# A change to a kernel

A Trainium2 kernel in raw Bass. Each change is traced through the code before it is run; then its result is given, and at the end why.

## The inputs

From the reference program:

~~~python
kernel_name = 'mk_hybrid_d1_jaxref_r8_d144c7'
~~~

The reference program's inputs, by name, type and shape:

~~~text
L0_attn_a_x: float32 [4, 1024, 128]
L0_attn_a_ln1_w: float32 [128]
L0_attn_a_ln1_b: float32 [128]
L0_attn_a_ln2_w: float32 [128]
L0_attn_a_ln2_b: float32 [128]
L0_attn_a_time_decay: float32 [128]
L0_attn_a_time_first: float32 [128]
L0_attn_a_tmk: float32 [128]
L0_attn_a_tmv: float32 [128]
L0_attn_a_tmr: float32 [128]
L0_attn_a_att_kw: float32 [128, 128]
L0_attn_a_att_vw: float32 [128, 128]
L0_attn_a_att_rw: float32 [128, 128]
L0_attn_a_att_ow: float32 [128, 128]
L0_attn_a_f_tmk: float32 [128]
L0_attn_a_f_tmr: float32 [128]
L0_attn_a_f_kw: float32 [512, 128]
L0_attn_a_f_rw: float32 [128, 128]
L0_attn_a_f_vw: float32 [128, 512]
L0_attn_b_Wq: float32 [128, 128]
L0_attn_b_bq: float32 [128]
L0_attn_b_Wk: float32 [128, 128]
L0_attn_b_bk: float32 [128]
L0_attn_b_Wv: float32 [128, 128]
L0_attn_b_bv: float32 [128]
L0_attn_b_Wo: float32 [128, 128]
L0_attn_b_bo: float32 [128]
L0_attn_b_gamma: float32 [128]
L0_attn_b_beta: float32 [128]
L0_attn_b_rel_bias: float32 [16, 32, 32]
L0_ffn_gate: float32 [128, 8]
L0_ffn_W1: float32 [8, 128, 256]
L0_ffn_b1: float32 [8, 256]
L0_ffn_W2: float32 [8, 256, 128]
L0_ffn_b2: float32 [8, 128]
~~~

## The kernel

This version passes the check below. Parts that the changes do not touch are left out, as marked.

~~~python
from contextlib import ExitStack
import numpy as np
import concourse.bass as bass
from concourse import mybir
F32 = mybir.dt.float32
BF16 = mybir.dt.bfloat16
F32R = mybir.dt.float32r
ALU = mybir.AluOpType
ACT = mybir.ActivationFunctionType
AX = mybir.AxisListType
P = 128
B, T, C = 4, 1024, 128
N = B * T
CH = 512
NCH = N // CH
NBLK = N // P
FB = 4
E, HB = 8, 2
# ... lines 19 to 21 left out
SW = 17
# ... lines 23 to 47 left out
class Steps:
    def __init__(self, sem, names):
        self.sem, self.names = sem, names
    def start(self, eng):
        eng.sem_inc(self.sem, len(self.names))
    def at(self, name, it):
        return it * len(self.names) + (self.names.index(name) + 1)
    def wait(self, eng, name, it):
        eng.wait_ge(self.sem, self.at(name, it))
def build(nc, x, w, out):
    with ExitStack() as ctx:
        def sb(name, shape, dt=F32):
            return ctx.enter_context(nc.sbuf_tensor(name, shape, dt))
        def sem(name):
            return ctx.enter_context(nc.semaphore(name))
        bank = [ctx.enter_context(nc.psum_tensor(f"bank{i}", [P, CH], F32)) for i in range(3)]
        psum_pair = [ctx.enter_context(nc.psum_tensor(f"pair{i}", [P, 2, CH], F32)) for i in range(2)]
        bank += [psum_pair[0][:, 0, :], psum_pair[0][:, 1, :], psum_pair[1][:, 0, :], psum_pair[1][:, 1, :]]
        bank.append(ctx.enter_context(nc.psum_tensor("bank7", [P, CH], F32)))
        bank = [b if i in (3, 4, 5, 6) else b[:, :] for i, b in enumerate(bank)]
        X = sb("X", [P, N])
        H = sb("H", [P, B * (T + 1) + CH + 1])
        centre = sb("centre", [P, P])
        mean_at = sb("mean_at", [P, 31 + NCH])
        parts_at = sb("parts_at", [P, 2])
        ident = sb("ident", [P, P])
        ident16 = sb("ident16", [P, P], BF16)
        pick = sb("pick", [P, NBLK], BF16)
        pick_e = sb("pick_e", [P, E], BF16)
        tie = sb("tie", [P, E])
        mask = sb("mask", [P, CH])
        mask_t = sb("mask_t", [P, P], BF16)
        vecs = sb("vecs", [P, 15])
# ... lines 81 to 89 stand in the diff
        ln_scratch = sb("ln_scratch", [P, 4, CH])
        with ExitStack() as room:
            HG_HI, HG_LO = (room.enter_context(nc.sbuf_tensor(name, [P, 4, HB, CH], F32R))
                            for name in ("gated_hi", "gated_lo"))
        XC = sb("XC", [P, N])
        XP = sb("XP", [P, N])
        with ExitStack() as room:
            w1_hi, w1_lo = (room.enter_context(nc.sbuf_tensor(name, [P, E, HB * P], F32R))
                            for name in ("w1_hi", "w1_lo"))
            w2_hi, w2_lo = (room.enter_context(nc.sbuf_tensor(name, [P, E, HB, P], F32R))
# ... lines 100 to 102 left out
        OPERANDS = 4 * E * HB * P + 2 * (N + CH)
        ARENA = 30 * 1024
        arena = sb("arena", [P, ARENA])
        used = [0]
        def cut(*dims, dt=F32):
            n = int(np.prod(dims))
# ... lines 109 to 111 left out
            assert used[0] <= ARENA, used
# ... lines 113 to 120 left out
        progs = {k: [] for k in ("pe", "dve", "act", "pool", "sp")}
        def vec(i):
            return vecs[:, i:i + 1]
        def col(t, a, n=CH):
            return t[:, bass.ds(a, n)]
        s_x = [sem(f"x_batch{i}_loaded") for i in range(B)]
# ... lines 127 to 133 stand in the diff
        n_const = 16 * len(consts)
        waits_met = {e.engine: sem(f"waits_met_{n}") for n, e in (("dve", nc.vector), ("pool", nc.gpsimd))}
        def apart(e):
            e.sem_inc(waits_met[e.engine], 1)
        def load_sp(sp):
            for c in range(4):
                sp.dma_start(X[:, c * T:(c + 1) * T], x[:, c * T:(c + 1) * T]).then_inc(s_x[c], 16)
            for dst, src in consts:
                sp.dma_start(dst, src).then_inc(s_const, 16)
        def load_act(act):
            for dst, src in first_consts:
                act.dma_start(dst, src).then_inc(s_first, 16)
# ... lines 146 to 157 stand in the diff
        def layer_norm(tag, src, keep_first, double, affine, shifted, pe_first, dve_first, wait_src=None):
            cent = sem(f"{tag}_centred")
            copied = sem(f"{tag}_copied")
            squared = sem(f"{tag}_squared")
# ... lines 162 to 175 stand in the diff
                pe_first(e)
                for c in range(NCH + 1):
                    if c < NCH:
                        if c >= 2:
                            e.wait_ge(copied, c - 1)
                        if wait_src:
                            wait_src(e, c)
                        e.matmul(bank[c % 2], centre[:, :], src[:, c * CH:(c + 1) * CH],
                                 start=True, stop=True).then_inc(cent, 1)
                    if c >= 1:
                        e.wait_ge(squared, c)
                        for g in range(4):
                            m = e.matmul(PV[32 * g:32 * g + 32], mean_at[:, NCH - c:NCH - c + 32],
                                         SQ[(c - 1) % 2][:, g * P:(g + 1) * P], start=(c == 1), stop=(c == NCH),
                                         skip_group_check=True)
# ... lines 191 to 197 stand in the diff
                        for i in range(4):
                            m = e.matmul(bank[3 + 2 * (c % 2) + s][:, i * P:(i + 1) * P],
                                         pick[:, 4 * c + i:4 * c + i + 1].to_broadcast([P, P]),
                                         rp[:, s, :], start=True, stop=True)
                    m.then_inc(spread, 1)
            def dve(e):
                dve_first(e)
                for c in range(NCH):
# ... lines 206 to 208 left out
                def step(ins):
                    n[0] += 1
                    ins.then_inc(dchain, 1)
                    e.wait_ge(dchain, n[0])
                e.wait_ge(summed, NCH)
# ... lines 214 to 216 left out
                step(e.tensor_scalar(ve, PV, EPS, None, ALU.add))
                e.wait_ge(rooted, 1)
                step(e.reciprocal(r1, sd))
                if double:
                    step(e.tensor_tensor(t1, PV, r1, ALU.mult))
                    step(e.tensor_tensor(t1, t1, r1, ALU.mult))
                    step(e.tensor_scalar(t1, t1, EPS, None, ALU.add))
                    e.wait_ge(rooted, 2)
                    step(e.reciprocal(r2, sd))
                    step(e.tensor_tensor(r12, r1, r2, ALU.mult))
                parts = [r12] if double else [r1]
                if keep_first:
                    parts.append(r1)
                for s, r in enumerate(parts):
                    a, q = rp[:, s, :], lr[:, s, :]
                    step(e.tensor_copy(a, r))
                    step(e.scalar_tensor_tensor(out=q, in0=a, scalar=parts_at[:, 0:1], in1=r,
                                                op0=ALU.mult, op1=ALU.add))
# ... lines 235 to 243 stand in the diff
                    hc = H[:, hcol(c):hcol(c) + CH]
                    if affine:
                        if c >= 2:
                            e.wait_ge(done, c - 1)
                        hc = TMP[c % 2]
                    ins = e.tensor_tensor(hc, xc, bank[3 + 2 * (c % 2)], ALU.mult)
                    ins.then_inc(normed, 1)
                    if keep_first:
                        e.tensor_tensor(XP[:, c * CH:(c + 1) * CH], xc, bank[4 + 2 * (c % 2)],
                                        ALU.mult).then_inc(normed, 1)
            def act(e):
                for c in range(NCH):
# ... lines 256 to 259 left out
                e.wait_ge(dchain, 1)
                e.activation(var[1][:, :], var[0][:, :], ACT.Sqrt).then_inc(rooted, 1)
                if double:
                    e.wait_ge(dchain, 5)
                    e.activation(var[1][:, :], var[3][:, :], ACT.Sqrt).then_inc(rooted, 1)
                if affine:
                    for c in range(NCH):
                        e.wait_ge(normed, scales * c + 1)
                        e.activation(H[:, hcol(c):hcol(c) + CH], TMP[c % 2], ACT.Identity,
                                     scale=vec(affine[0]), bias=vec(affine[1])).then_inc(done, 1)
# ... lines 270 to 272 left out
            if affine:
                return lambda e, c: e.wait_ge(done, c)
            return lambda e, c: e.wait_ge(normed, scales * c)
        def time_mix():
# ... lines 277 to 285 left out
            G1, G3, PM = [[cut(CH), cut(CH)] for _ in range(3)]
            NUM, DN, RW = G1, G3, PM
# ... lines 288 to 301 left out
            def f_pool(e):
                pool.start(e)
                with e.Fori(1, B + 1) as it:
                    for c in range(2):
                        dve.wait(e, f"m{c}", it)
                        act.wait(e, f"ex{c}", it - 1)
                        e.tensor_tensor(EA[c][:, 2, :], PP[:, c * CH:(c + 1) * CH], PM[c],
                                        ALU.subtract).then_inc(pool.sem, 1)
                    for c in range(2):
                        act.wait(e, f"ex{c}", it)
                        dve.wait(e, f"bb{c}", it)
                        e.tensor_tensor(G3[c], EX[c][:, 2, :], BB[:, c * CH:(c + 1) * CH],
                                        ALU.mult).then_inc(pool.sem, 1)
                        pool.wait(e, f"h{c}", it)
                        e.tensor_tensor(G3[c], G3[c], EX[c][:, 3, :], ALU.add).then_inc(pool.sem, 1)
                        e.tensor_tensor(G1[c], EX[c][:, 2, :], AA[:, c * CH:(c + 1) * CH],
                                        ALU.mult).then_inc(pool.sem, 1)
            def f_act(e):
# ... lines 320 to 322 left out
                with e.Fori(1, B + 1) as it:
# ... lines 324 to 335 left out
            def f_pe(e):
                e.wait_ge(ready, 3)
                def kvr_of(c, first):
                    for m in range(3):
                        for half in range(2):
                            last = e.matmul(bank[3 * c + m], wm[:, m, half, :], col(H, first - half),
                                            start=(half == 0), stop=(half == 1))
                    last.then_inc(kvr, 1)
                kvr_of(0, 1)
                kvr_of(1, 1 + CH)
                def body(it, last):
                    if not last:
# ... lines 348 to 357 left out
                with e.Fori(1, B) as it:
                    body(it, False)
                body(B, True)
            def f_dve(e):
# ... lines 362 to 366 left out
                e.tensor_scalar(mix1, vecs[:, TMK:TMR + 1], -1.0, 1.0, ALU.mult, ALU.add).then_inc(ready, 1)
                e.wait_ge(ready, 2)
                for m in range(3):
                    e.tensor_scalar(wm[:, m, 0, :], wts[:, m, :], vecs[:, TMK + m:TMK + m + 1], None, ALU.mult)
                    last = e.tensor_scalar(wm[:, m, 1, :], wts[:, m, :], mix1[:, m:m + 1], None, ALU.mult)
                last.then_inc(ready, 1)
                e.tensor_scalar(negw, negw, -1.0, None, ALU.mult).then_inc(ready, 1)
# ... lines 374 to 378 left out
                def add(c, it):
                    e.wait_ge(owd, it * 2 + (c - 1))
                    xp = col(XP, it * T - T + c * CH)
                    e.tensor_tensor(xp, bank[6 + c], xp, ALU.add).then_inc(tm_added, 1)
                def body(it, first):
# ... lines 384 to 407 left out
                    for c in range(2):
                        act.wait(e, f"ex{c}", it)
# ... lines 410 to 429 left out
                    def rw(c):
                        w_(f"ns{c}")
                        inc(e.tensor_tensor(RW[c], NUM[c], DN[c], ALU.mult))
# ... lines 433 to 441 left out
                with e.Fori(2, B + 1) as it:
                    body(it, False)
                add(0, B)
                add(1, B)
            for k, f in (("sp", f_sp), ("pool", f_pool), ("act", f_act), ("pe", f_pe), ("dve", f_dve)):
# ... lines 447 to 450 left out
        def channel_mix(wait_h):
            wk, wr, wv = cut(FB * P), cut(P), cut(FB, P)
            mix1 = cut(2)
            TK, TR, XK, XR = [[cut(CH), cut(CH)] for _ in range(4)]
            R = [cut(FB, CH), cut(FB, CH)]
            Q = [cut(FB, CH), cut(FB, CH)]
# ... lines 457 to 461 left out
            hidden = sem("cm_hidden_done")
# ... lines 463 to 471 left out
            def f_pe(e):
                e.sem_inc(hidden, 6)
                e.wait_ge(load, 48)
                with e.Fori(1, B + 1) as it:
                    for c in range(2):
                        mixed.wait(e, f"xr{c}", it)
                        for m in range(FB):
                            if m % 2 == 0:
                                act.wait(e, ("ra", "rb")[m // 2] + str(1 - c), it - 1 if c == 0 else it)
                            last = e.matmul(psum_pair[m // 2][:, m % 2, :], wk[:, m * P:(m + 1) * P], XK[c],
                                            start=True, stop=True)
                            if m % 2:
                                last.then_inc(hidden, 1)
                        act.wait(e, f"sg{c}", it - 1)
                        e.matmul(bank[c], wr, XR[c], start=True, stop=True).then_inc(hidden, 1)
                    for c in range(2):
# ... lines 488 to 490 left out
                        for m in range(FB):
                            last = e.matmul(bank[(2, 7)[c]], wv[:, m, :], Q[c][:, m, :],
                                            start=(m == 0), stop=(m == FB - 1))
                        last.then_inc(out_d, 1)
            def f_act(e):
                act.start(e)
                with e.Fori(1, B + 1) as it:
                    for c in range(2):
                        for k in range(2):
                            e.wait_ge(hidden, it * 6 + (3 * c + k + 1))
# ... lines 501 to 504 left out
                        e.wait_ge(hidden, it * 6 + (3 * c + 3))
                        dve.wait(e, f"kv{c}", it - 1)
                        e.activation(SR[c], bank[c], ACT.Sigmoid).then_inc(act.sem, 1)
            def f_pool(e):
                tm_done(e)
                pool.start(e)
                with e.Fori(1, B + 1) as it:
                    for c in range(2):
                        at = it * T + (c * CH - T)
                        dve.wait(e, f"xa{c}", it - 1)
                        e.tensor_tensor(XS[c], col(X, at), col(XP, at), ALU.add).then_inc(pool.sem, 1)
                    for c in range(2):
                        act.wait(e, f"rb{c}", it)
                        e.tensor_tensor(Q[c][:, 2:4, :], R[c][:, 2:4, :], R[c][:, 2:4, :],
                                        ALU.mult).then_inc(pool.sem, 1)
            def f_dve(e):
                wait_h(e, NCH)
                e.tensor_scalar(mix1, vecs[:, FTMK:FTMR + 1], -1.0, 1.0, ALU.mult, ALU.add).then_inc(ready, 1)
# ... lines 523 to 525 left out
                def mixes(it):
                    for c in range(2):
                        at = it * (T + 1) + (c * CH - T)
                        e.wait_ge(hidden, it * 6 - 3 + 3 * c)
                        for t, m in ((TK, 0), (TR, 1)):
                            e.tensor_scalar(t[c], col(H, at - 1), mix1[:, m:m + 1], None, ALU.mult)\
                                .then_inc(mixed.sem, 1)
                        mixed.wait(e, f"tk{c}", it)
                        e.scalar_tensor_tensor(out=XK[c], in0=col(H, at), scalar=vec(FTMK), in1=TK[c],
                                               op0=ALU.mult, op1=ALU.add).then_inc(mixed.sem, 1)
                        mixed.wait(e, f"tr{c}", it)
                        e.scalar_tensor_tensor(out=XR[c], in0=col(H, at), scalar=vec(FTMR), in1=TR[c],
                                               op0=ALU.mult, op1=ALU.add).then_inc(mixed.sem, 1)
                def body(it, last):
                    for c in range(2):
                        act.wait(e, f"ra{c}", it)
                        e.tensor_tensor(Q[c][:, 0:2, :], R[c][:, 0:2, :], R[c][:, 0:2, :], ALU.mult)\
                            .then_inc(dve.sem, 1)
                    if not last:
                        mixes(it + 1)
                    for c in range(2):
                        at = it * T + (c * CH - T)
                        e.wait_ge(out_d, it * 2 + (c - 1))
                        act.wait(e, f"sg{c}", it)
                        e.tensor_tensor(KV[c], bank[(2, 7)[c]], SR[c], ALU.mult).then_inc(dve.sem, 1)
                        dve.wait(e, f"kv{c}", it)
                        pool.wait(e, f"xs{c}", it)
                        e.tensor_tensor(col(X, at), KV[c], XS[c], ALU.add).then_inc(dve.sem, 1)
                mixes(1)
                with e.Fori(1, B) as it:
                    body(it, False)
                body(B, True)
            for k, f in (("sp", f_sp), ("pool", f_pool), ("act", f_act), ("pe", f_pe), ("dve", f_dve)):
                progs[k].append(f)
            return dve
        def experts(tag, before, wait_h, last_stage):
            used[0] = OPERANDS
            w1, w2 = cut(E, HB * P), cut(E, HB, P)
            gw = cut(32)
# ... lines 565 to 570 stand in the diff
            G3 = arena[:, r0:r0 + NBLK * P // 2].bitcast(BF16).rearrange("p (b n) -> p b n", b=NBLK)
            LP, PA, KA, O1, O2 = (cut(NBLK, E) for _ in range(5))
            m1, m2, m3 = cut(NBLK), cut(NBLK), cut(NBLK)
            load = sem(f"{tag}_weights")
            zero = sem(f"{tag}_zeroed")
            logit = sem(f"{tag}_logits")
            lt_in = sem(f"{tag}_logits_in_sbuf")
            lg_turned = sem(f"{tag}_logits_turned")
            lg_in = sem(f"{tag}_logits_token_major")
            chain = sem(f"{tag}_gate_chain")
            expd = sem(f"{tag}_gate_exp")
# ... lines 582 to 587 stand in the diff
            added = sem(f"{tag}_added")
            AHEAD, Y_AHEAD = 2, 4
            LEAD = 3
            hi_done = sem(f"{tag}_hidden_hi")
            lo_done = sem(f"{tag}_hidden_lo")
# ... lines 593 to 596 left out
            def f_sp(e):
                before(e)
                for dst, src in ((gw[:, 0:E], w["gate"]), (w1, w["W1"]), (w2, w["W2"])):
                    e.dma_start(dst, src).then_inc(load, 16)
                if last_stage:
                    stored = sem("stored")
                    with e.Fori(1, NCH + 1) as it:
                        e.wait_ge(added, it + AHEAD)
                        e.dma_start(out[:, bass.ds(it * CH - CH, CH)], col(X, it * CH - CH)).then_inc(stored, 16)
                    e.wait_ge(stored, 16 * NCH)
            def f_pool(e):
                before(e)
                e.memset(gw[:, E:32], 0.0)
                e.memset(GT[:, N:N + CH], 0.0)
                e.memset(G3, 0.0).then_inc(zero, 1)
# ... lines 612 to 614 left out
                e.tensor_tensor(w1_lo[:], w1, w1_hi[:].bitcast(F32), ALU.subtract).then_inc(w_split, 1)
                for c in range(NCH):
                    r = slice(c * CH, (c + 1) * CH)
                    e.wait_ge(hi_in, c + 1)
                    e.tensor_tensor(h_lo[:, r], H[:, r], h_hi[:, r].bitcast(F32), ALU.subtract).then_inc(in_split, 1)
                e.wait_ge(w_hi, 2)
                e.tensor_tensor(w2_lo[:], w2, w2_hi[:].bitcast(F32), ALU.subtract).then_inc(w_split, 1)
# ... lines 622 to 624 left out
            def f_pe(e):
                def hidden(s, at, ex):
                    for k in range(HB):
                        ks = slice(k * P, (k + 1) * P)
                        e.matmul(psum_pair[s][:, k, :], w1_hi[:, ex, ks], col(h_hi, at), start=True, stop=False)
# ... lines 630 to 638 stand in the diff
                    for g in range(4):
                        c = 4 * half + g
                        wait_h(e, c + 1)
                        m = e.matmul(lt_bank[half][32 * g:32 * g + 32], gw, H[:, c * CH:(c + 1) * CH],
                                     start=True, stop=True)
                    m.then_inc(logit, 1)
                for half in range(2):
                    e.wait_ge(lt_in, half + 1)
                    for k in range(4):
                        m = e.transpose(lg_bank[half][:, k * P:(k + 1) * P], LT[half][:, k * P:(k + 1) * P], ident[:, :])
# ... lines 649 to 656 stand in the diff
                        e.wait_ge(turned_s, q - 1)
# ... lines 658 to 690 stand in the diff
                                hi, lo = HG_HI[:, ex % 4, k, :], HG_LO[:, ex % 4, k, :]
                                e.matmul(yb, w2_hi[:, ex, k, :], hi, start=False, stop=False)
                                e.matmul(yb, w2_hi[:, ex, k, :], lo, start=False, stop=False)
                                m = e.matmul(yb, w2_lo[:, ex, k, :], hi, start=False,
                                             stop=(ex == E - 1 and k == HB - 1))
                            m.then_inc(y_done, 1)
            def f_act(e):
# ... lines 698 to 700 left out
                def hi_of_input(half):
                    for c in range(4 * half, 4 * half + 4):
                        wait_h(e, c + 1)
                        r = slice(c * CH, (c + 1) * CH)
# ... lines 705 to 708 left out
                def token_major(half):
                    e.wait_ge(lg_turned, half + 1)
                    src = lg_bank[half].rearrange("p (k g r) -> p g k r", k=4, g=4)[:, :, :, 0:E]
# ... lines 712 to 714 left out
                logits_in(0)
                hi_of_input(1)
                logits_in(1)
                token_major(0)
                token_major(1)
# ... lines 720 to 726 stand in the diff
                    for k in range(HB):
                        ins = e.activation(R[ex % 2][:, k, :], psum_pair[ex % 2][:, k, :], ACT.Relu,
                                           bias=b1[:, ex * HB + k:ex * HB + k + 1])
                    ins.then_inc(relu_d, 1)
                relu(0, 0)
                with e.Fori(1, NCH // 2 + 1) as it:
                    for cc in range(2):
                        for ex in range(E):
                            s = it * 2 * E + ((cc - 2) * E + ex)
                            relu(s + 1, (ex + 1) % E)
# ... lines 737 to 743 stand in the diff
                    n[0] += 1
                    ins.then_inc(chain, 1)
                    if dep:
                        e.wait_ge(chain, n[0])
                e.wait_ge(load, n_load)
                if tag == "f1":
                    e.wait_ge(s_b2, 96)
                    b2c = sem("b2_chain")
                    cnt = [0]
                    def st(ins):
# ... lines 754 to 764 stand in the diff
                e.wait_ge(lg_in, 2)
                step(e.tensor_reduce(m1, lg, AX.X, ALU.max))
                step(e.tensor_tensor(LP, lg, over(m1), ALU.subtract))
                e.wait_ge(expd, 1)
                step(e.tensor_reduce(m1, PA, AX.X, ALU.max))
                step(e.tensor_tensor(KA, PA, over(m1), ALU.is_ge))
                step(e.tensor_tensor(KA, KA, tie_b, ALU.mult))
                step(e.tensor_reduce(m2, KA, AX.X, ALU.max))
                step(e.tensor_tensor(O1, KA, over(m2), ALU.is_equal))
                step(e.scalar_tensor_tensor(out=LP, in0=O1, scalar=-2.0, in1=PA, op0=ALU.mult, op1=ALU.add))
                step(e.tensor_reduce(m1, LP, AX.X, ALU.max))
                step(e.tensor_tensor(KA, LP, over(m1), ALU.is_ge))
                step(e.tensor_tensor(KA, KA, tie_b, ALU.mult))
                step(e.tensor_reduce(m2, KA, AX.X, ALU.max))
                step(e.tensor_tensor(O2, KA, over(m2), ALU.is_equal))
                step(e.tensor_tensor(O1, O1, O2, ALU.add))
                step(e.tensor_tensor(PA, PA, O1, ALU.mult))
                step(e.tensor_reduce(m3, PA, AX.X, ALU.add))
                step(e.reciprocal(m1, m3))
                step(e.tensor_tensor(PA, PA, over(m1), ALU.mult))
                e.wait_ge(zero, 1)
                step(e.tensor_copy(G3[:, :, 0:E], PA))
                step(e.tensor_tensor(KA, PA, G3[:, :, 0:E], ALU.subtract))
# ... lines 788 to 793 stand in the diff
                    e.tensor_copy(GT[:, q * CH:(q + 1) * CH], turn[q % 2][:, 0:CH]).then_inc(turned_s, 1)
# ... lines 795 to 802 stand in the diff
                                    bank[1 + ex % 2].unsqueeze(1).to_broadcast([P, HB, CH]),
                                    ALU.mult).then_inc(gated, 1)
                def add(chunk, cc):
                    e.wait_ge(y_done, (chunk + 1) * E + Y_AHEAD)
                    xc = col(X, chunk * CH)
                    e.tensor_tensor(xc, bank[(0, 7)[cc]], xc, ALU.add).then_inc(added, 1)
                def body(it, first):
# ... lines 810 to 830 stand in the diff
            return lambda e: e.wait_ge(added, NCH + AHEAD)
        scr_q = nc.dram_tensor("scratch_q_parts", (B, 3, 2, P, CH), BF16, kind="Internal").ap()
        scr_k = nc.dram_tensor("scratch_k_parts", (B, 3, P, T), BF16, kind="Internal").ap()
        scr_v = nc.dram_tensor("scratch_values", (B, HG, P, VG), F32, kind="Internal").ap()
        scr_rel = nc.dram_tensor("scratch_bias_parts", (HG, 3, HG, S, T), BF16, kind="Internal").ap()
        scr_max = nc.dram_tensor("scratch_max_parts", (HG, 3, HG * 8, P), BF16, kind="Internal").ap()
        def attention(before, wait_h):
# ... lines 838 to 851 left out
            QF, KF, QR, KR = (XC[:, i * T:(i + 1) * T] for i in range(4))
            half_ = 3 * T // 2
            Q3, K3 = ([m.bitcast(BF16).rearrange("p (a n) -> p a n", a=3) for m in (XP[:, at:at + half_], cut(half_))]
                      for at in (0, half_))
# ... lines 856 to 892 left out
            def step(hg, with_max, before_=None):
                ev, left = [], list(ITEMS) if with_max else []
                for i in range(NP_):
                    for half in range(2):
                        t = 2 * i + half
                        ev.append(("scores", t, hg, 0))
                        if before_:
                            ev += ending(t, *before_)
                        for _ in range(SPREAD[t]):
                            if left:
                                ev.append(("piece", left.pop(0), hg, 0))
                    if i >= 1:
                        ev.append(("pv", i - 1, hg, 0))
                    if i == HALF_END[0] + 2:
                        ev.append(("turn_out", 0, hg, 0))
                return ev + [("piece", p, hg, 0) for p in left]
# ... lines 909 to 922 left out
            def batch(last):
                first = step(0, True, (HG - 1, -1))
                cut_at = first.index(("scores", HEAD_T, 0, 0))
                rest = first[cut_at:]
                for hg in range(1, HG):
                    rest += step(hg, not last or hg < 2, (hg - 1, 0))
                    if last and hg == HG - 1:
# ... lines 930 to 944 left out
            assert n_body == IPB
# ... lines 946 to 952 left out
            def over_batches(eng, head, body):
                head()
                with eng.Fori(1, B) as it:
                    body(it, False)
                body(B, True)
            def load_slot(e, b, hg):
                bs = bass.ds(b, 1)
                rows = slice(hg * 32, (hg + 1) * 32)
                def move(dst, src):
                    e.dma_start(dst, src).then_inc(slot_ld[hg], 16)
                for part, row, reps in ((0, 0, 3), (1, 3 * D, 2), (2, 5 * D, 1)):
# ... lines 964 to 977 left out
            def send_maxima(e, n, slot, par):
# ... lines 979 to 981 left out
                rows = scr_max[slot].rearrange("t r i -> t (r i)")
                e.dma_start(QL[MAX0:ROWS, slot].rearrange("p a j n -> p (a j n)"), rows).then_inc(nm_loaded[slot], 16)
# ... lines 984 to 989 left out
            def f_sp(e):
# ... lines 991 to 1001 left out
                def load_grid(hg):
                    e.wait_ge(rel_st[hg % 2], 16 * (hg // 2) + 16)
                    for p in range(3):
                        rows = slice(REL0 + p * SW, REL0 + (p + 1) * SW)
# ... lines 1006 to 1019 left out
                for st, n in ((stored[0], 32), (stored[1], 32), (v_stored, 16)):
                    e.sem_inc(st, n)
# ... lines 1022 to 1028 left out
                for st, n in ((stored[0], 64), (stored[1], 64), (v_stored, 48)):
                    e.wait_ge(st, n)
# ... lines 1031 to 1047 left out
            def f_pool(e):
# ... lines 1049 to 1051 left out
                def split_maxima(n, par, after):
# ... lines 1053 to 1056 left out
                    e.tensor_scalar(N3[par][0:32, 0, :], NF[0:32], 1.0, None, ALU.mult).then_inc(nm_chain, 1)
                    e.wait_ge(nm_chain, n * 3 + 1)
                    e.tensor_tensor(NR[0:32], NF[0:32], N3[par][0:32, 0, :], ALU.subtract).then_inc(nm_chain, 1)
                    e.wait_ge(nm_chain, n * 3 + 2)
                    apart(e)
                    e.tensor_scalar(N3[par][0:32, 1, :], NR[0:32], 1.0, None, ALU.mult).then_inc(nm_chain, 1)
# ... lines 1063 to 1072 left out
            def f_act(e):
# ... lines 1074 to 1110 left out
                e.sem_inc(exp_done, 2)
                e.sem_inc(os_done, 1)
                def turned(it, hg, half, last=False):
# ... lines 1114 to 1116 left out
                def copy_out(it, hg, half, last=False):
                    e.wait_ge(pv_done, it * 40 + (10 * hg + HALF_END[half] + 1 + NPB - 40))
                    e.wait_ge(ring_ready, turned(it, hg - 1, half, last and hg > 1) if hg else turned(it, HG - 1, half) - IPB)
# ... lines 1120 to 1144 left out
            def f_pe(e):
# ... lines 1146 to 1155 left out
                wait_h(e, NCH)
# ... lines 1157 to 1198 left out
                e.sem_inc(pv_done, NPB)
# ... lines 1200 to 1263 left out
            def f_dve(e):
                for hg in range(HG):
                    full, rest_, parts = ((QF, QR, Q3), (KF, KR, K3))[hg % 2]
                    parts = parts[0]
# ... lines 1268 to 1270 left out
                    e.tensor_copy(parts[:, 0, :], full).then_inc(rel_ch, 1)
                    e.wait_ge(rel_ch, 4 * hg + 1)
                    e.tensor_tensor(rest_, full, parts[:, 0, :], ALU.subtract).then_inc(rel_ch, 1)
                    e.wait_ge(rel_ch, 4 * hg + 2)
                    e.tensor_copy(parts[:, 1, :], rest_).then_inc(rel_ch, 1)
                    e.wait_ge(rel_ch, 4 * hg + 3)
                    e.tensor_tensor(parts[:, 2, :], rest_, parts[:, 1, :], ALU.subtract).then_inc(rel_ch, 1)
                dve_s.start(e)
                for st in rel_st:
                    e.wait_ge(st, 16 * HG // 2)
                with e.Fori(1, B // 2 + 1) as it2:
                    for bb in range(2):
# ... lines 1283 to 1289 left out
                        e.tensor_tensor(QR, QF, Q3[bb][:, 0, :], ALU.subtract).then_inc(dve_s.sem, 1)
                        dve_s.wait(e, "k1", it)
                        e.tensor_tensor(KR, KF, K3[bb][:, 0, :], ALU.subtract).then_inc(dve_s.sem, 1)
# ... lines 1293 to 1297 left out
                        e.tensor_tensor(Q3[bb][:, 2, :], QR, Q3[bb][:, 1, :], ALU.subtract).then_inc(dve_s.sem, 1)
                        dve_s.wait(e, "k2", it)
                        e.tensor_tensor(K3[bb][:, 2, :], KR, K3[bb][:, 1, :], ALU.subtract).then_inc(dve_s.sem, 1)
                def item(pieces, par, bk, no):
                    for i, (j, qb, _, n, diag, c0) in enumerate(pieces):
                        src = bk[:, c0:c0 + n]
                        if diag:
                            apart(e)
                            ins = e.tensor_tensor_reduce(dump[no % 2][i][:, 0:n], src, mask[:, CH - n:CH], 1.0,
                                                         1e8 * NEG, ALU.add, ALU.max,
# ... lines 1308 to 1314 left out
                def maxima(n, bk):
                    if not isinstance(n, int) or n >= 1:
                        e.wait_ge(nm_ready, n)
                    e.tensor_scalar(NF[0:32], bk[0:32, 0:P], -1.0, None, ALU.mult).then_inc(ring_free, 1)
                no = 0
                for g in range(2):
                    for i, p in enumerate(ITEMS):
# ... lines 1322 to 1330 left out
                def run(events, it0):
                    for kind, arg, hg, db, local in events:
# ... lines 1333 to 1344 left out
                        elif kind == "turn_out":
# ... lines 1346 to 1349 left out
                            e.tensor_tensor(o.rearrange("p k (j d) -> p k j d", j=HG), v[:, :, :, 0:D],
                                            RC[arg].unsqueeze(3).to_broadcast([P, 4, HG, D]), ALU.mult)\
# ... lines 1352 to 1354 left out
                        elif kind == "out":
                            xc = col(X, it * T + (arg * CH - T))
                            e.scalar_tensor_tensor(out=xc, in0=bk, scalar=vec(BO), in1=xc, op0=ALU.add,
                                                   op1=ALU.add).then_inc(ring_free, 1)
                over_batches(e, lambda: run(HEAD, 1), lambda it, last: run(LAST if last else BODY, it))
            for k, f in (("sp", f_sp), ("pool", f_pool), ("act", f_act), ("pe", f_pe), ("dve", f_dve)):
# ... lines 1361 to 1371 left out
        def wait_ln1(e):
            h1(e, NCH)
# ... lines 1374 to 1396 left out
        def _(e):
            for f in progs["sp"]:
# ... lines 1399 to 1415 left out
def bf16_bits(a):
    return (np.ascontiguousarray(a, dtype=np.float32).view(np.uint32) >> 16).astype(np.uint16)
def shape_constants():
    eye = np.eye(P, dtype=np.float32)
    mean_at = np.zeros((P, 31 + NCH), np.float32)
    mean_at[:, [NCH - 1, 2 * NCH - 1, 3 * NCH - 1]] = 1.0 / C
    pick = np.zeros((P, NBLK), np.float32)
    parts_at = np.zeros((P, 2), np.float32)
    pick_e = np.zeros((P, E), np.float32)
    for p in range(3):
        for g in range(4):
# ... lines 1427 to 1433 stand in the diff
    m = np.zeros((T, S), np.float32)
    for n in range(T - 1):
        m[n, n // k] += k - n % k
        m[n, min(n // k + 1, S - 1)] += n % k
    keys = np.zeros((3 * SW + 3, T), np.float32)
    for p in range(3):
        keys[p * SW:(p + 1) * SW, :T // 2] = m[:T // 2, :SW].T
# ... lines 1441 to 1447 stand in the diff
        "grid_t": np.ascontiguousarray(m.T), "key_rows": bf16_bits(keys),
    }
def layouts(inp):
    a = {k: np.asarray(v) for k, v in inp.items()}
# ... lines 1452 to 1454 left out
    t = {
        "x": a[A + "x"].reshape(N, C).T,
        "vecs": np.stack([a[A + k] for k in ("ln1_w", "ln1_b", "ln2_w", "ln2_b", "time_decay", "time_first",
                                             "tmk", "tmv", "tmr", "f_tmk", "f_tmr")]
                         + [a[Bt + k] for k in ("gamma", "beta", "bo", "bv")], axis=1),
        "bqk": np.stack([by_width(a[Bt + "bq"]), by_width(a[Bt + "bk"])], axis=1),
        "att_kvr": np.stack([a[A + "att_kw"].T, a[A + "att_vw"].T, a[A + "att_rw"].T], axis=1),
# ... lines 1462 to 1464 left out
        "f_vw": a[A + "f_vw"].T.reshape(FB, P, C).transpose(1, 0, 2),
        "gate": a[F + "gate"],
        "W1": a[F + "W1"].transpose(1, 0, 2),
        "b1": a[F + "b1"].reshape(E * HB, P).T,
        "W2": a[F + "W2"].reshape(E, HB, P, C).transpose(2, 0, 1, 3),
        "b2": a[F + "b2"],
        "wqkv": np.stack([by_width(a[Bt + "Wq"]).T, by_width(a[Bt + "Wk"]).T, a[Bt + "Wv"].T], axis=1),
# ... lines 1472 to 1474 left out
    return {k: np.ascontiguousarray(v) for k, v in t.items()}
def kernel(**inputs):
# ... lines 1477 to 1480 left out
    for name, v in {**layouts(inputs), **shape_constants()}.items():
        arrays[f"in_{name}"] = v
        aps[name] = nc.dram_tensor(f"in_{name}", v.shape, mybir.dt.from_np(v.dtype), kind="ExternalInput").ap()
        if v.dtype == np.uint16:
            aps[name] = aps[name].bitcast(BF16)
    out = nc.dram_tensor("out", (C, N), F32, kind="ExternalOutput").ap()
# ... lines 1487 to 1489 left out
    return np.ascontiguousarray(r.results[0]["out"].T).reshape(B, T, C)
~~~

## The check

Each version is built for the chip and then run in the instruction-level simulator with its race detector on. The run must end, and the outputs must be finite and agree with the reference within bounds. A version can fail by a data race, a semaphore race, a deadlock, NaN or inf, wrong values, a read of memory that it has not written, or a refusal by the build. The simulator fills memory that was never written with NaN and refuses most reads of bytes that still belong to an earlier tile. The race detector takes semaphore waits and drains, with what follows from them, as order. Queue order serves between TensorE's matmuls and transposes, except in the row-tile case below; on another engine it does not order a compute instruction's write after an earlier compute instruction's read, whatever the distance. It also counts as data races, when nothing orders them, two engines on one PSUM bank and 32-partition quadrant, reads included; two matmuls from different row tiles of one tiling mode into one bank and quadrant; and two Pool instructions in which different Q7 cores both read or both write the same 16 partitions, the cores being counted from each operand's start partition. A wait on an engine's compute instruction covers its earlier compute instructions. Most reads of SBUF or PSUM bytes last written under another tensor's name are refused, padding included.

## Change 1, to the kernel above

~~~diff
--- before.py
+++ after.py
@@ -81,9 +81,10 @@
         (LN1W, LN1B, LN2W, LN2B, DECAY, FIRST, TMK, TMV, TMR, FTMK, FTMR, GAM, BET, BO, BV) = range(15)
         bqk = sb("bqk", [P, 2])
         b1 = sb("b1", [P, E * HB])
-        b2rep = sb("b2rep", [P, 3, P])
-        b2p = sb("b2p", [P, 3, P], BF16)
-        b2t = sb("b2t", [P, 2, P])
+        b2_at = sb("b2_at", [P, 2])
+        b2rep = sb("b2rep", [P, P])
+        b2p = sb("b2p", [P, P], BF16)
+        b2t = sb("b2t", [P, P])
         var = [sb(f"lnv{i}", [P, P]) for i in range(6)]
         rp = sb("rp", [P, 2, P], BF16)
         lr = sb("lr", [P, 2, P])
@@ -127,7 +128,7 @@
         s_first = sem("first_constants_loaded")
         s_const = sem("constants_loaded")
         first_consts = [(centre[:, :], w["centre"]), (mean_at[:, :], w["mean_at"])]
-        consts = [(parts_at[:, :], w["parts_at"]), (ident[:, :], w["ident"]),
+        consts = [(parts_at[:, :], w["parts_at"]), (b2_at[:, :], w["b2_at"]), (ident[:, :], w["ident"]),
                   (ident16[:, :], w["ident16"]), (pick[:, :], w["pick"]), (pick_e[:, :], w["pick_e"]),
                   (tie[:, :], w["tie"]), (mask[:, :], w["mask"]), (mask_t[:, :], w["mask_t"]), (vecs[:, :], w["vecs"]),
                   (bqk[:, :], w["bqk"]), (b1[:, :], w["b1"])]
@@ -146,12 +147,11 @@
         s_b2 = sem("b2_loaded")
         s_b2z = sem("b2_zeroed")
         def zero_b2(pool):
-            pool.memset(b2rep[:, :, :], 0.0).then_inc(s_b2z, 1)
+            pool.memset(b2rep[:, :], 0.0).then_inc(s_b2z, 1)
         def load_b2(sp):
             sp.wait_ge(s_b2z, 1)
-            for k in range(3):
-                for part in range(3 - k):
-                    sp.dma_start(b2rep[part * E:(part + 1) * E, k, :], w["b2"]).then_inc(s_b2, 16)
+            for k in range(6):
+                sp.dma_start(b2rep[k * E:(k + 1) * E, :], w["b2"]).then_inc(s_b2, 16)
         progs["pool"].append(zero_b2)
         progs["sp"] += [load_sp, load_b2]
         progs["act"].append(load_act)
@@ -162,14 +162,14 @@
             summed = sem(f"{tag}_summed")
             dchain = sem(f"{tag}_dve_chain")
             rooted = sem(f"{tag}_rooted")
-            scaled = sem(f"{tag}_scale_parts")
             spread = sem(f"{tag}_spread")
             normed = sem(f"{tag}_normed")
-            done = sem(f"{tag}_done")
+            done = sem(f"{tag}_done") if affine else None
             SQ = [ln_scratch[:, i, :] for i in (0, 1)]
             TMP = [ln_scratch[:, i, :] for i in (2, 3)]
             PV = bank[2][:, 0:P]
             scales = 2 if keep_first else 1
+            CHAIN = 2 + (5 if double else 0) + 5 * scales
             def hcol(c):
                 return c * CH + (c // 2 + 1 if shifted else 0)
             def pe(e):
@@ -191,7 +191,7 @@
                         m.then_inc(summed, 1)
                 for c in range(NCH):
                     if c == 0:
-                        e.wait_ge(scaled, 1)
+                        e.wait_ge(dchain, CHAIN)
                     if c >= 2:
                         e.wait_ge(normed, scales * (c - 1))
                     for s in range(scales):
@@ -235,9 +235,8 @@
                     step(e.tensor_copy(a, q))
                     step(e.scalar_tensor_tensor(out=q, in0=a, scalar=parts_at[:, 1:2], in1=q,
                                                 op0=ALU.mult, op1=ALU.add))
-                    last = e.tensor_copy(a, q)
-                    if s == len(parts) - 1:
-                        last.then_inc(scaled, 1)
+                    step(e.tensor_copy(a, q))
+                assert n[0] == CHAIN
                 for c in range(NCH):
                     e.wait_ge(spread, c + 1)
                     xc = XC[:, c * CH:(c + 1) * CH]
@@ -565,6 +564,7 @@
             LT = [cut(CH), cut(CH)]
             lg = cut(NBLK, E)
             GT = cut(N + CH, dt=BF16)
+            GC = [ln_scratch[:, i, 0:CH // 2].bitcast(BF16) for i in range(2)]
             HGT = [cut(HB, CH), cut(HB, CH)]
             r0 = used[0]
             R = [cut(HB, CH), cut(HB, CH)]
@@ -582,6 +582,8 @@
             turned = sem(f"{tag}_gates_turned")
             turned_s = sem(f"{tag}_gates_in_sbuf")
             z_done = sem(f"{tag}_hidden_done")
+            gates_in = sem(f"{tag}_gates_spread")
+            chunk_in = sem(f"{tag}_chunk_gates")
             relu_d = sem(f"{tag}_relu_done")
             gated = sem(f"{tag}_gated")
             y_done = sem(f"{tag}_expert_out_done")
@@ -630,9 +632,12 @@
                         e.matmul(psum_pair[s][:, k, :], w1_hi[:, ex, ks], col(h_lo, at), start=False, stop=False)
                         m = e.matmul(psum_pair[s][:, k, :], w1_lo[:, ex, ks], col(h_hi, at), start=False, stop=True)
                     return m
-                def spread_gate(s, at, ex):
-                    return e.matmul(bank[1 + s], pick_e[:, ex:ex + 1].to_broadcast([P, P]), col(GT, at),
-                                    start=True, stop=True)
+                def spread_gates(gc, ex):
+                    for r in range(2):
+                        rows = slice(32 * r, 32 * r + 32)
+                        m = e.matmul(bank[1 + r], pick_e[rows, ex + r:ex + r + 1].to_broadcast([32, P]),
+                                     gc[rows], start=True, stop=True)
+                    m.then_inc(gates_in, 1)
                 e.wait_ge(load, n_load)
                 e.wait_ge(zero, 1)
                 for half in range(2):
@@ -649,8 +654,8 @@
                     m.then_inc(lg_turned, 1)
                 e.wait_ge(w_split, 1)
                 e.wait_ge(in_split, 1)
-                hidden(0, 0, 0)
-                hidden(1, 0, 1)
+                hidden(0, 0, 0).then_inc(z_done, 1)
+                hidden(1, 0, 1).then_inc(z_done, 1)
                 e.wait_ge(chain, N_GATE)
                 for q in range(NCH):
                     if q >= 2:
@@ -658,33 +663,32 @@
                     for i in range(4):
                         m = e.transpose(turn[q % 2][:, i * P:(i + 1) * P], G3[:, 4 * q + i, :], ident16[:, :])
                     m.then_inc(turned, 1)
-                def z(s, at, ex):
-                    spread_gate(s, at, ex)
-                    hidden(s, at, ex).then_inc(z_done, 1)
-                e.wait_ge(turned_s, NCH)
+                def z(place, at, ex, gc):
+                    e.wait_ge(relu_d, place - 1 + AHEAD)
+                    hidden(ex % 2, at, ex).then_inc(z_done, 1)
+                    if ex % 2 == 0:
+                        e.wait_ge(gated, place + AHEAD)
+                        spread_gates(gc, ex)
+                e.wait_ge(chunk_in, 1)
+                spread_gates(GC[0], 0)
                 e.wait_ge(w_split, 2)
                 e.wait_ge(zero, 2)
-                for ex in range(2):
-                    spread_gate(ex, 0, ex).then_inc(z_done, 1)
-                e.wait_ge(relu_d, 1 + AHEAD)
-                e.wait_ge(gated, 1 + AHEAD)
-                z(0, 0, 2)
+                z(2, 0, 2, GC[0])
                 with e.Fori(1, NCH // 2 + 1) as it:
                     for cc in range(2):
                         yb = bank[(0, 7)[cc]]
                         at = it * 2 * CH + (cc - 2) * CH
                         for ex in range(E):
                             s = it * 2 * E + ((cc - 2) * E + ex)
-                            e.wait_ge(relu_d, s + (LEAD - 1) + AHEAD)
-                            e.wait_ge(gated, s + (LEAD - 1) + AHEAD)
                             if ex + LEAD < E:
-                                z((ex + LEAD) % 2, at, ex + LEAD)
+                                z(s + LEAD, at, ex + LEAD, GC[cc])
                             else:
-                                z((ex + LEAD) % 2, at + CH, ex + LEAD - E)
+                                if ex + LEAD == E:
+                                    e.wait_ge(chunk_in, it * 2 + cc)
+                                z(s + LEAD, at + CH, ex + LEAD - E, GC[1 - cc])
                             if ex == 0:
                                 e.wait_ge(added, it * 2 + (cc - 2) + AHEAD - 1)
-                                for k in range(3):
-                                    e.matmul(yb, b2p[:, k, :], col(GT, at), start=(k == 0), stop=False)
+                                e.matmul(yb, b2p[0:64, :], GC[cc][0:64], start=True, stop=False)
                             e.wait_ge(hi_done, s + 1 + AHEAD)
                             e.wait_ge(lo_done, s + 1 + AHEAD)
                             for k in range(HB):
@@ -720,7 +724,7 @@
                 e.wait_ge(chain, 2)
                 e.activation(PA, LP, ACT.Exp).then_inc(expd, 1)
                 e.sem_inc(relu_d, AHEAD)
-                e.wait_ge(chain, N_GATE)
+                e.wait_ge(turned, NCH)
                 def relu(s, ex):
                     e.wait_ge(z_done, s + 1)
                     e.wait_ge(gated, s - 1 + AHEAD)
@@ -737,7 +741,7 @@
                             e.wait_ge(gated, s + 1 + AHEAD)
                             e.wait_ge(y_done, s - 3 + Y_AHEAD)
                             e.activation(HG_HI[:, ex % 4], HGT[ex % 2], ACT.Copy).then_inc(hi_done, 1)
-            N_GATE = 2 + 16 + 5
+            N_GATE = 2 + 16 + 7
             def f_dve(e):
                 n = [0]
                 def step(ins, dep=True):
@@ -754,11 +758,11 @@
                         cnt[0] += 1
                         ins.then_inc(b2c, 1)
                         e.wait_ge(b2c, cnt[0])
-                    st(e.tensor_copy(b2p[:, :, :], b2rep[:, :, :]))
-                    st(e.tensor_tensor(b2t[:, :, :], b2rep[:, 1:3, :], b2p[:, 1:3, :], ALU.subtract))
-                    st(e.tensor_copy(b2p[:, 1:3, :], b2t[:, :, :]))
-                    st(e.tensor_tensor(b2t[:, 1, :], b2t[:, 1, :], b2p[:, 2, :], ALU.subtract))
-                    st(e.tensor_copy(b2p[:, 2, :], b2t[:, 1, :]))
+                    st(e.tensor_copy(b2p[:, :], b2rep[:, :]))
+                    for k, full in enumerate((b2rep, b2t)):
+                        st(e.scalar_tensor_tensor(out=b2t[:, :], in0=b2p[:, :], scalar=b2_at[:, k:k + 1],
+                                                  in1=full[:, :], op0=ALU.mult, op1=ALU.add))
+                        st(e.tensor_copy(b2p[:, :], b2t[:, :]))
                 def over(t):
                     return t.unsqueeze(2).to_broadcast([P, NBLK, E])
                 tie_b = tie[:, :].unsqueeze(1).to_broadcast([P, NBLK, E])
@@ -788,6 +792,8 @@
                 step(e.tensor_copy(G3[:, :, E:2 * E], KA))
                 step(e.tensor_tensor(LP, KA, G3[:, :, E:2 * E], ALU.subtract))
                 step(e.tensor_copy(G3[:, :, 2 * E:3 * E], LP))
+                step(e.tensor_copy(G3[:, :, 32:32 + 3 * E], G3[:, :, 0:3 * E]), False)
+                step(e.tensor_copy(G3[:, :, 3 * E:4 * E], G3[:, :, 0:E]))
                 assert n[0] == N_GATE
                 for q in range(NCH):
                     e.wait_ge(turned, q + 1)
@@ -795,8 +801,9 @@
                 e.sem_inc(gated, AHEAD)
                 e.sem_inc(added, AHEAD)
                 e.sem_inc(lo_done, AHEAD)
-                def gate(s, ex):
+                def gate(s, pair, ex):
                     e.wait_ge(relu_d, s + 1 + AHEAD)
+                    e.wait_ge(gates_in, pair + 1)
                     e.wait_ge(hi_done, s - 1 + AHEAD)
                     e.wait_ge(lo_done, s - 1 + AHEAD)
                     e.tensor_tensor(HGT[ex % 2], R[ex % 2],
@@ -810,21 +817,34 @@
                     for cc in range(2):
                         for ex in range(E):
                             s = it * 2 * E + ((cc - 2) * E + ex)
-                            gate(s + 1, (ex + 1) % E)
+                            gate(s + 1, it * E + ((cc - 2) * E + ex + 1) // 2, (ex + 1) % E)
                             e.wait_ge(gated, s + 1 + AHEAD)
                             e.wait_ge(hi_done, s + 1 + AHEAD)
                             e.tensor_tensor(HG_LO[:, ex % 4], HGT[ex % 2], HG_HI[:, ex % 4].bitcast(F32),
                                             ALU.subtract).then_inc(lo_done, 1)
                             if ex == LEAD and not (first and cc == 0):
                                 add(it * 2 + (cc - 3), 1 - cc)
-                gate(0, 0)
+                gate(0, 0, 0)
                 body(1, True)
                 with e.Fori(2, NCH // 2 + 1) as it:
                     body(it, False)
+                e.sem_inc(gated, 1)
                 add(NCH - 1, 1)
             def f_pool2(e):
                 e.sem_inc(y_done, Y_AHEAD)
                 e.sem_inc(hi_done, AHEAD)
+                e.wait_ge(turned_s, NCH)
+                for c in range(2):
+                    e.tensor_copy(GC[c][0:64], GT[0:64, c * CH:(c + 1) * CH]).then_inc(chunk_in, 1)
+                def copy_chunk(n, buf):
+                    e.wait_ge(gates_in, n * (E // 2) - E // 2)
+                    e.wait_ge(y_done, n * E - 2 * E + 1 + Y_AHEAD)
+                    apart(e)
+                    e.tensor_copy(buf[0:64], col(GT, n * CH)[0:64]).then_inc(chunk_in, 1)
+                with e.Fori(1, NCH // 2) as it:
+                    for c in range(2):
+                        copy_chunk(it * 2 + c, GC[c])
+                copy_chunk(NCH, GC[0])
             for k, f in (("sp", f_sp), ("pool", f_pool), ("pool", f_pool2), ("act", f_act), ("pe", f_pe),
                          ("dve", f_dve)):
                 progs[k].append(f)
@@ -1427,7 +1447,10 @@
             rows = slice(32 * g + NCH * p, 32 * g + NCH * (p + 1))
             pick[rows, g::4] = np.eye(NCH)
             parts_at[rows] = [(0, 0), (-1, 0), (-1, -1)][p]
-        pick_e[p * E:(p + 1) * E] = np.eye(E)
+        pick_e[p * E:(p + 1) * E] = pick_e[32 + p * E:32 + (p + 1) * E] = np.eye(E)
+    b2_at = np.zeros((P, 2), np.float32)
+    b2_at[24:32] = (-1, -1)
+    b2_at[32:48] = (-1, 0)
     mask = np.zeros((P, CH), np.float32)
     mask[:, CH - P:] = np.where(np.arange(P)[None, :] > np.arange(P)[:, None], NEG, 0.0)
     k = (T - 1) // (S - 1)
@@ -1441,7 +1464,7 @@
         keys[p * SW:(p + 1) * SW, T // 2:] = m[T // 2:, S - SW:].T
     keys[3 * SW:] = 1.0
     return {
-        "centre": eye - np.float32(1.0 / C), "mean_at": mean_at, "parts_at": parts_at, "ident": eye, "ident16": bf16_bits(eye),
+        "centre": eye - np.float32(1.0 / C), "mean_at": mean_at, "parts_at": parts_at, "b2_at": b2_at, "ident": eye, "ident16": bf16_bits(eye),
         "pick": bf16_bits(pick), "pick_e": bf16_bits(pick_e),
         "tie": np.tile((E - np.arange(E)).astype(np.float32), (P, 1)), "mask": mask,
         "mask_t": bf16_bits(mask[:, CH - P:].T),
~~~

### Trace

1. Hunks in diff order.
 - Allocations: `b2_at` [P,2] is new; `b2rep`, `b2p`, `b2t` shrink to [P,P].
 - `consts` gains `b2_at`; `n_const` follows its length.
 - `load_b2`: six DMAs of [8,128] into rows 0-47.
 - `layer_norm`: `scaled` is dropped, PE waits `dchain` at `CHAIN`; `done` exists only if affine.
 - `experts`: `GC` is two bf16 [P,512] views in `ln_scratch` slots 0 and 1; `gates_in` and `chunk_in` are new.
 - PE: `spread_gates` fills banks 1 and 2 from row tiles 0 and 32; the first two `hidden` calls increment `z_done`; the bias becomes one K=64 matmul.
 - ACT waits `turned`; `N_GATE` grows by 2.
 - DVE: b2 split rewritten, two G3 copies, a `gates_in` wait, and a final `sem_inc(gated, 1)`.
 - Pool: `f_pool2` copies chunks.
 - Constants: `pick_e`, `b2_at`.

2. Layer-norm count. Is `CHAIN` right? Steps: `ve`, `r1` = 2; with `double`, three on `t1`, then `r2`, `r12` = 5; per part, copy, stt, copy, stt, copy = 5. ACT's waits `dchain` 1 and 5 match `ve` as step 1 and the last `t1` as step 5, so no hidden step shifts the count. Only DVE increments `dchain`, so `CHAIN` means the last `rp` copy landed. All printed uses of `done` sit under `affine`.

3. Bias parts. Rows 0-23 of `b2_at` are (0,0): `b2p` stays the high part. Rows 32-47 are (-1,0): the first pass leaves the residual, the second keeps it, giving the middle part. Rows 24-31 are (-1,-1): the low part. Rows 48-127 are zero from the memset. Each `st` waits before the next, so in-place `b2t` is ordered. The DMAs still total 96. `b2_at` is loaded under `s_const` with `parts_at`, which DVE reads in the earlier layer norm; that wait is in an omitted line, and its amount is not printed at the place of use.

4. Gate rows. After the copies, G3 columns are hi 0-7, mid 8-15, lo 16-23, hi 24-31, hi/mid/lo 32-55, zero 56-63. The product with `b2p` is (hi+mid+lo)·high + hi·low + hi·mid + mid·mid: the same six products as the old three matmuls. `pick_e` is zero in rows 24-31 and 56-63, so each 32-row tile sums hi+mid+lo once. The `False` step writes columns 32-55, and the next writes 24-31 from 0-7: no overlap between them. Two steps were added and `N_GATE` rose by two.

5. R aliases G3 (2048 fp32 words at `r0`). `z_done` is now 2 before the transposes; can `relu(0)` overwrite G3 while PE reads it? ACT has `e.wait_ge(turned, NCH)` first, so all transposes are complete, and they follow `chain` at `N_GATE`. Closed.

6. GC memory. `ln_scratch` slots 0 and 1 are SQ. Pool first writes after `turned_s` 8, which follows PE transposes, hence the SQ matmuls earlier on PE. In a later layer norm SQ is written behind `cent`, whose matmul follows PE's GC reads. The tensor name is unchanged, so the name rule holds.

7. First trips. `chunk_in` 1 comes from Pool after `turned_s` 8; then `spread_gates(GC[0], 0)` gives `gates_in` 1. `z(2)` waits `relu_d` 3 (relu 0), then `gated` 4, i.e. gates 0 and 1. Gate 0 needs `relu_d` 3, `gates_in` 1; gate 1 needs relu 1 (`z_done` 2, already there), pair = 8 + (-15//2) = 0, `gates_in` 1, and `hi_done`, `lo_done` 2 from the initial increments. No cycle.

8. Middle trip, s=1: `z(4)` waits `relu_d` 5 (relu 2) then `gated` 6 (gates 0-3). Gate 3 needs relu 3 (place 3 was issued at s=0), hi 1 and lo 1. Hi 1 needs `y_done` 2 of an initial 4. In general, at odd s PE waits for gate s+2, which needs hi and lo of s, and hi of s needs y only through s-4. `add` at local ex=3 needs the previous chunk's y, finished before PE reaches that point. No cycle.

9. Chunk copies. Chunk n reuses the buffer of n-2. `gates_in` 4n-4 is all four spreads through n-2; `y_done` 8n-11 is the first expert of n-2, covering its earlier bias matmul. For n=2 these are 4 and 5. PE in chunk m waits `chunk_in` m+2 at ex=5, so chunk m+1 is present; `GC[1 - cc]` is its parity. The Pool loop covers 2..7 and then 8, whose GT tail Pool zeroed. That memset is behind `zero` 1, which DVE waited before the `turned_s` copies that Pool waited on: ordered. Both Pool operands start at partition 0, so no Q7 core crosses.

10. Last trip, s=63: place 66 waits `relu_d` 67 (relu 64, present) and `gated` 68. DVE ends with gate 64, giving 67, so the extra `sem_inc` is needed. It comes before `add(NCH - 1, 1)` and after hi 63, which needs `y_done` 64, through place 59: reached. Could that increment be mistaken for gate 64's? It may precede gate 64's completion, but no wait asks for 67. The 66 waits were met earlier: DVE itself waited 66, ACT's 66 precedes hi 63, and PE's at place 64 precedes gate 64. The 68 wait needs every increment. Closed.

11. PSUM and row tiles. Among the spreads, bank 1 takes only row tile 0 and bank 2 only row tile 32, so no two row tiles of the spreads share a bank. Each overwrite waits `gated` through place-1, so DVE reads are over. The increment sits on the second matmul; the Trainium skill's tensor-engine page states that matmuls complete in program order and that one increment on the last is sound. If the omitted `turn` definition uses banks 1 and 2, `chunk_in` 1 follows `turned_s` 8 anyway. The K=64 matmul in bank 0 or 7 is followed by K=128 ones: a different mode with the same first row, so the rule about one mode's row tiles does not apply. The last spread precedes the last `y_done`, so whatever waits `added` sees it finished.

12. Legality. lhsT and rhs of each spread share start partition 0 or 32 with 32 rows, bf16. The skill's tensor page allows 32-row tiles at those starts, and its PSUM page bars GpSimd from PSUM; these Pool copies are SBUF to SBUF. SBUF use falls.

13. Weighing: no fault follows from the printed lines. The riskiest new access is Pool overwriting a GC buffer still read by PE, closed by `e.wait_ge(gates_in, n * (E // 2) - E // 2)` with the `y_done` wait. The next is relu over G3, closed by the `turned` wait. Residual doubt lies in how mixed 64- and 128-row matmuls in one bank are treated, and in omitted lines. The forecast is a pass.

Verdict before the run: it passes the check (chance of passing: 81 in 100).

### Result

The version passed the check.

## Why change 1 passed

A near version deadlocked:

~~~text
DeadlockException: Deadlock detected!
simulate(): machine quiescent with 23 timeline(s) still parked — deadlock:
  core 0 I-2283: parked on SemWait { wait: SyncWait { sync_type: semaphore, id: 169, ant_name: Some("f1_added"), wait_mode: sem_ge_imm, wait_value: Some(10), wait_reg: None }, receive_overhead_ns: 35 }
  core 0 I-3438: parked on SemWait { wait: SyncWait { sync_type: semaphore, id: 167, ant_name: Some("f1_gated"), wait_mode: sem_ge_reg, wait_value: None, wait_reg: Some("PE_tmp_3435") }, receive_overhead_ns: 29 }
[cut]
~~~

From that version to this one:

~~~diff
--- before.py
+++ after.py
@@ -829,4 +829,5 @@
                 with e.Fori(2, NCH // 2 + 1) as it:
                     body(it, False)
+                e.sem_inc(gated, 1)
                 add(NCH - 1, 1)
             def f_pool2(e):
~~~

The easiest break is PE's last prefetch. At s=63, ex=7, the call is `z(66, at + CH, 2, ...)`. Because ex 2 is even, `e.wait_ge(gated, place + AHEAD)` asks for 68.

DVE supplies AHEAD = 2 plus gates 0 to 64, which is 65, so 67 in all. PE would stop before the y matmuls of s=63. `add(NCH - 1, 1)` needs `y_done` 68 (8·8 + 4), which only those matmuls complete. `added` would then stay at 9, while `e.wait_ge(added, NCH + AHEAD)` asks for 10.

The near version's run fits this. I-3438 is parked on `f1_gated` with the register `PE_tmp_3435`, likely PE's wait for 68, since the register value is not printed. I-2283 is parked on `f1_added` at 10.

The one differing line, `e.sem_inc(gated, 1)` before the last `add`, makes 68 reachable. It weakens no earlier wait, because the other waits on `gated` stop at 66 and DVE itself has already waited for 66. A value of 68 still needs gate 64, so the surplus spread cannot overwrite bank 1 while DVE reads it. The deciding rule, that a wait is met only if the increments reach its value, comes from the code's counts and the message.

On a chip. No chip run of this version is shown, and a pass in the simulator leaves that open.

The trace in hindsight. The forecast was right. Step 10 decided it: 2 + 65 = 67 against a wait for 68, the extra increment placed before the last `add`, and no wait asking for 67. The near version's deadlock bears out that the line is needed.

The pass settles, for the checker only, step 13's doubt about a K=64 matmul followed by K=128 ones in one bank. It also settles, for the checker only, the parts that rested on left-out lines: the `s_const` wait for `b2_at` in step 3, the SQ writers in step 6 and the `turn` banks in step 11.

To carry over. When a software-pipelined loop prefetches past its end and the prefetch gains a semaphore wait, total the increments at the last trip against that wait, and check that any make-up increment comes before the waits that depend on it and satisfies no earlier one too soon.
